# A change to a kernel

A Trainium2 kernel in raw Bass. Each change is traced through the code before it is run; then its result is given, and at the end why.

## The inputs

From the reference program:

~~~python
kernel_name = 'mk_audio_tower_d2_tok_audfeat4096_r4_3700bc'
~~~

The reference program's inputs, by name, type and shape:

~~~text
x: float32 [16, 64, 2048]
L0_tok_conv_in_w: float32 [128, 64, 7]
L0_tok_dw_w: float32 [128, 1, 5]
L0_tok_dw_b: float32 [128]
L0_tok_pw_w: float32 [128, 128, 1]
L0_tok_gn1_w: float32 [128]
L0_tok_gn1_b: float32 [128]
L0_tok_gn2_w: float32 [128]
L0_tok_gn2_b: float32 [128]
L0_attn_Wq: float32 [4096, 1024]
L0_attn_Wk: float32 [1024, 1024]
L0_attn_Wv: float32 [1024, 1024]
L0_attn_Wo: float32 [1024, 4096]
L0_ffn_route_w: float32 [8, 1024]
L0_ffn_A: float32 [8, 16, 1024]
L0_ffn_Bw: float32 [8, 1024, 16]
L1_ffn_W: float32 [1024, 1024]
L1_ffn_b: float32 [1024]
L1_ffn_Wq: float32 [256, 1024]
L1_ffn_Wk: float32 [256, 1024]
L1_ffn_A: float32 [8, 16, 1024]
L1_ffn_Bm: float32 [8, 1024, 16]
~~~

## The kernel

This version passes the check below. Parts that the changes do not touch are left out, as marked.

~~~python
from contextlib import ExitStack
from dataclasses import dataclass
import concourse.bass as bass
from concourse import mybir
F32 = mybir.dt.float32
F32R = mybir.dt.float32r
I32 = mybir.dt.int32
ALU = mybir.AluOpType
ACT = mybir.ActivationFunctionType
AX = mybir.AxisListType
P = 128
NB = 16
# ... lines 13 to 26 left out
        self.engine, self.sem, self.base, self.n = engine, sem, base, 0
# ... lines 28 to 41 left out
def landing(nc, ctx, name, shape):
    with nc.sbuf_tensor(f"{name}_raw", shape, F32) as raw:
        pass
    return raw, ctx.enter_context(nc.sbuf_tensor(name, shape, F32R))
# ... lines 46 to 53 left out
def after(engine, sem, count):
    if not early(count, 1):
        engine.wait_ge(sem, count + 1)
# ... lines 57 to 85 left out
class QuarterRows:
    LINKS = 3 * QB + 1 + RSQRT_LINKS + 1
    UNITS = 2 * QB
    def __init__(self, nc, ctx, h, ident):
        def sb(n, shape, dt=F32):
            return ctx.enter_context(nc.sbuf_tensor(f"qr_{n}", shape, dt))
        def sem(n):
            return ctx.enter_context(nc.semaphore(f"qr_{n}"))
# ... lines 94 to 102 left out
        self.normed = sem("normed")
        self.turned = sem("turned")
        self.hi_done, self.lo_done = sem("xhi_done"), sem("xlo_done")
        prime(nc, [self.norm, self.normed, self.turned, self.hi_done, self.lo_done])
# ... lines 107 to 120 left out
    def normalize(self, act, qt, b):
# ... lines 122 to 124 left out
        act.activation(self.xn[b % 2][:, :], row(self.h, qt * QB + b), ACT.Identity,
                       bias=self.shift[:, b:b + 1], scale=self.rstd[:, b:b + 1]).then_inc(self.normed, 1)
    def turn(self, pe, qt, banks, *batches):
        for b in batches:
            after(pe, self.normed, qt * QB + b + 1)
            for c in range(2):
                if b > 0:
                    after(pe, self.lo_done, qt * self.UNITS + 2 * b + c - 1)
# ... lines 133 to 142 left out
    def low(self, dve, qt, banks, b):
        for c in range(2):
            after(dve, self.hi_done, qt * self.UNITS + 2 * b + c + 1)
            tiles, cols = slice(c * KT // 2, (c + 1) * KT // 2), slice(b * P, (b + 1) * P)
            dve.tensor_tensor(self.x_lo[:, tiles, cols], banks[:, c, :].rearrange("p (k t) -> p k t", t=P),
                              self.x_hi[:, tiles, cols].bitcast(F32), ALU.subtract).then_inc(self.lo_done, 1)
def conv_stage(nc, h, ident, ones_mean, x, conv_w, dw_w, chan, pw_wT, rows, w_stage):
# ... lines 150 to 155 left out
    with ExitStack() as ctx:
        def sb(name, shape, dt=F32):
            return ctx.enter_context(nc.sbuf_tensor(name, shape, dt))
        def sem(name):
            return ctx.enter_context(nc.semaphore(name))
# ... lines 161 to 442 left out
def attention_stage(nc, h, ident, w_o, rope, rows, w_stage, next_rstd, next_shift):
    ROPED = TILES - 1
    with ExitStack() as ctx:
        def sb(name, shape, dt=F32):
            return ctx.enter_context(nc.sbuf_tensor(name, shape, dt))
        def sem(name):
            return ctx.enter_context(nc.semaphore(name))
        def psum(name):
            return ctx.enter_context(nc.psum_tensor(name, [P, BANK], F32))
# ... lines 452 to 488 left out
        out_mm, added = sem("at_out_mm"), sem("at_added")
        prime(nc, [whi_done, wlo_done, wohi_done, wolo_done, ahead,
                   proj_done, roped, vT_done, rope_mul, v_turned, vhi_done, vlo_done, sc_done, top_done, ntop_done,
                   exp_done, rtotal_done, probs_done, pT_mm, phi_done, plo_done, ov_mm, ohi_done, olo_done, out_mm, added])
# ... lines 493 to 529 left out
        with nc.Block() as block:
# ... lines 531 to 558 left out
            def _(act):
# ... lines 560 to 564 left out
                def split_o(s, r):
                    act.wait_ge(o_staged[r % 2], (s * (HEADS // 2) + r // 2 + 1) * 16)
                    if r == 0:
                        after(act, out_mm, s * QB)
# ... lines 569 to 582 left out
                def o_split(n):
                    after(act, ov_mm, n + 1)
                    after(act, out_mm, n)
# ... lines 586 to 653 left out
            def _(dve):
# ... lines 655 to 706 left out
                def add(qt, n, b, nxt):
                    after(dve, out_mm, n + 1)
# ... lines 709 to 711 left out
                def step(qt, g, par, att, nxt, turn):
# ... lines 713 to 800 left out
                    if turn_next:
                        after(dve, rows.normed, (qt + 1) * QB)
# ... lines 803 to 811 left out
            def _(pe):
                def project(qt, s, g, j):
                    after(pe, wlo_done, tile_at(s, j) + 1)
                    if j == 0:
                        after(pe, rows.lo_done, (qt + 1) * rows.UNITS)
# ... lines 817 to 850 left out
                def outputs(s, n, b, nxt):
# ... lines 852 to 866 left out
                    last.then_inc(out_mm, 1)
# ... lines 868 to 912 left out
class Weight:
    CHUNK = 1024
    def __init__(self, nc, ctx, name, src, hi=None):
# ... lines 916 to 921 left out
        self.lo_done = ctx.enter_context(nc.semaphore(f"{name}_lo_done"))
# ... lines 923 to 934 left out
    def low(self, e, chunks):
        for c in chunks:
            e.wait_ge(self.hi_done, c + 1)
            cols = self.cols(c)
            e.tensor_tensor(self.lo[:, cols], self.raw[:, cols], self.hi[:, cols].bitcast(F32), ALU.subtract)\
             .then_inc(self.lo_done, 1)
# ... lines 941 to 968 left out
class RowTables:
    def __init__(self, nc, ctx):
        def table(n):
            return ctx.enter_context(nc.sbuf_tensor(f"rt_{n}", [P, NB], F32))
        self.rstd, self.shift, self.gain = table("rstd"), table("shift"), table("gain")
        self.scale, self.bias = table("scale"), table("bias")
class TileStats:
    AFTER = 1 + RSQRT_LINKS + 1
    def __init__(self, nc, ctx, name, h, st=None, ring=NB):
        def sb(n, shape):
            return ctx.enter_context(nc.sbuf_tensor(f"{name}_{n}", shape, F32))
# ... lines 980 to 1009 left out
class MixtureRows:
    LINKS = 3 + RSQRT_LINKS + 1
    def __init__(self, nc, ctx, h, ident, shared, tp, rstd, shift):
        def sem(n):
            return ctx.enter_context(nc.semaphore(f"mx_{n}"))
# ... lines 1015 to 1022 left out
        self.norm, self.normed, self.turned, self.hi_done = sem("norm"), sem("normed"), sem("turned"), sem("xhi_done")
        self.sems = [self.norm, self.normed, self.turned, self.hi_done]
# ... lines 1025 to 1044 left out
    def normalize(self, act, t):
# ... lines 1046 to 1048 left out
        act.activation(self.xn, self.h[:, t, :], ACT.Identity, bias=self.all_shift[:, t:t + 1],
                       scale=self.all_rstd[:, t:t + 1]).then_inc(self.normed, 1)
    def turn(self, pe, t):
        after(pe, self.normed, t + 1)
# ... lines 1053 to 1084 left out
class Signals:
    def __init__(self, nc, ctx, name):
        def sem(n):
            return ctx.enter_context(nc.semaphore(f"{name}_{n}"))
        self.normed, self.turned, self.hi_done, self.lo_done = (sem(n) for n in ("normed", "turned", "xhi", "xlo"))
        self.q_done, self.ka_done, self.gate, self.exp_done = (sem(n) for n in ("q", "ka", "gate", "exp"))
        self.wh_done, self.wt_mm, self.wthi_done, self.wtlo_done = (sem(n) for n in ("wh", "wt_mm", "wthi", "wtlo"))
        self.out_mm = sem("out_mm")
        self.all = [self.normed, self.turned, self.hi_done, self.lo_done, self.q_done, self.ka_done, self.gate,
                    self.exp_done, self.wh_done, self.wt_mm, self.wthi_done, self.wtlo_done, self.out_mm]
class Final:
    SC = float(DK) ** -0.5
    GATE_LINKS = 6
    def __init__(self, nc, ctx, h, ident, shared, tp, ka, qp, out, w, qka, bm, tables):
        def sem(name):
            return ctx.enter_context(nc.semaphore(f"fn_{name}"))
# ... lines 1101 to 1118 left out
    def normalize(self, act, s, t):
        after(act, s.turned, t)
        act.activation(self.xn, row(self.h, t), ACT.Identity, bias=self.tables.bias[:, bass.ds(t, 1)],
                       scale=self.tables.scale[:, bass.ds(t, 1)]).then_inc(s.normed, 1)
    def turn(self, pe, s, t):
        after(pe, s.normed, t + 1)
        after(pe, s.lo_done, t)
# ... lines 1126 to 1129 left out
    def high(self, act, s, t, par):
        after(act, s.turned, t + 1)
        after(act, s.out_mm, t - 1)
        act.copy(self.x_hi[par], self.tp[:, :, :].rearrange("p a (k t) -> p (a k) t", t=P)).then_inc(s.hi_done, 1)
    def low(self, dve, s, t, par):
        after(dve, s.hi_done, t + 1)
        dve.tensor_tensor(self.x_lo[par], self.tp[:, :, :].rearrange("p a (k t) -> p (a k) t", t=P),
                          self.x_hi[par].bitcast(F32), ALU.subtract).then_inc(s.lo_done, 1)
# ... lines 1138 to 1147 left out
    def queries(self, pe, s, t, par):
        after(pe, s.lo_done, t + 1)
# ... lines 1150 to 1159 left out
    def corrections(self, pe, s, t, par):
# ... lines 1161 to 1167 left out
        mm.then_inc(s.out_mm, 1)
# ... lines 1169 to 1205 left out
    def add(self, dve, t, par):
        after(dve, self.sig.out_mm, t + 1)
# ... lines 1208 to 1276 left out
def delay_average(nc, held, ctx, h, ident, f_dram, g_dram, lags, rstd, shift, turn_banks, product_banks):
    def sb(name, shape, dt=F32):
        return ctx.enter_context(nc.sbuf_tensor(name, shape, dt))
# ... lines 1280 to 1292 left out
    S = len(TURNS)
# ... lines 1294 to 1296 left out
        ins().then_inc(done, 1)
    def sync(sp):
        sp.dma_start(fwd[:, :, :].rearrange("p k n -> p (k n)"), f_dram).then_inc(tables, 16)
        sp.dma_start(inv[:, :, :].rearrange("p k n -> p (k n)"), g_dram).then_inc(tables, 16)
        sp.dma_start(lag_row[:, :], lags).then_inc(tables, 16)
    def scalar(act):
        act.wait_ge(cleared, 1)
        with act.Fori(0, NB) as t:
            turn(act, t, "xn", lambda: act.activation(
                xn[:, :], row(h, t), ACT.Identity,
                bias=shift[:, bass.ds(t, 1)], scale=rstd[:, bass.ds(t, 1)]))
            turn(act, t, "xT", lambda: act.copy(xT[:, :, :], tp[:, :, :]))
            turn(act, t, "x_spectrum", lambda: act.copy(xs[:, :, :], mm[:, :, :]))
            turn(act, t, "powerT", lambda: act.copy(xT[:, 0:5, :], tp[:, 0:5, :]))
            turn(act, t, "corr", lambda: act.copy(corr[:, :], mm[:, :, :].rearrange("p a n -> p (a n)")))
            turn(act, t, "exp", lambda: act.activation(
                weights[:, 0:TOP_K], best[:, 0:TOP_K], ACT.Exp, bias=minus[:, :], accum_out=total[:, :]))
            turn(act, t, "wT", lambda: act.copy(xT[:, :, :], tp[:, :, :]))
            turn(act, t, "w_spectrum", lambda: act.copy(ws[:, :, :], mm[:, :, :]))
            turn(act, t, "aT", lambda: act.copy(xT[:, :, :], tp[:, :, :]))
    def vector(dve):
        dve.wait_ge(tables, 48)
        dve.memset(power[:, KT // 2, :], 0.0).then_inc(cleared, 1)
        def product(out, a, b):
            return lambda: dve.tensor_tensor(out, a, b, ALU.mult)
        with dve.Fori(0, NB) as t:
            turn(dve, t, "re2", product(sq[:, 0, :], xs[:, 0, :], xs[:, 0, :]))
            turn(dve, t, "im2", product(sq[:, 1, :], xs[:, 1, :], xs[:, 1, :]))
            turn(dve, t, "power", lambda: dve.tensor_tensor(flat[:, 0:HALF], sq[:, 0, :], sq[:, 1, :], ALU.add))
            turn(dve, t, "power_0", lambda: dve.tensor_copy(flat[:, 0:1], sq[:, 0, 0:1]))
            turn(dve, t, "power_512", lambda: dve.tensor_copy(flat[:, HALF:HALF + 1], sq[:, 1, 0:1]))
            after(dve, done, t * S + TURNS.index("best"))
            dve.memset(dummy[:, :], 0.0)
            dve.max(best[:, :], corr[:, :]).then_inc(done, 1)
            after(dve, done, t * S + TURNS.index("at"))
            dve.memset(dummy[:, :], 0.0)
            dve.max_index(at[:, :], best[:, :], corr[:, :]).then_inc(done, 1)
            turn(dve, t, "at_f", lambda: dve.tensor_copy(at_f[:, :], at[:, :]))
            turn(dve, t, "minus", lambda: dve.tensor_scalar(minus[:, :], best[:, 0:1], -1.0, None, ALU.mult))
            turn(dve, t, "rtotal", lambda: dve.reciprocal(rtotal[:, :], total[:, :]))
            turn(dve, t, "weights", lambda: dve.tensor_scalar(
                weights[:, 0:TOP_K], weights[:, 0:TOP_K], rtotal[:, :], None, ALU.mult))
            for j in range(TOP_K):
                dst = spread if j == 0 else one
                turn(dve, t, "spread_0" if j == 0 else f"one_{j}", lambda: dve.tensor_scalar(
                    dst[:, :], lag_row[:, :], at_f[:, j:j + 1], weights[:, j:j + 1], ALU.is_equal, ALU.mult))
                if j:
                    turn(dve, t, f"spread_{j}", lambda: dve.tensor_tensor(
                        spread[:, :], spread[:, :], one[:, :], ALU.add))
            turn(dve, t, "rr", product(sq[:, 0, :], xs[:, 0, :], ws[:, 0, :]))
            turn(dve, t, "ii", product(sq[:, 1, :], xs[:, 1, :], ws[:, 1, :]))
            turn(dve, t, "re", lambda: dve.tensor_tensor(am[:, 0, :], sq[:, 0, :], sq[:, 1, :], ALU.add))
            turn(dve, t, "ir", product(sq[:, 0, :], xs[:, 1, :], ws[:, 0, :]))
            turn(dve, t, "ri", product(sq[:, 1, :], xs[:, 0, :], ws[:, 1, :]))
            turn(dve, t, "im", lambda: dve.tensor_tensor(am[:, 1, :], sq[:, 0, :], sq[:, 1, :], ALU.subtract))
            turn(dve, t, "re_0", product(am[:, 0, 0:1], xs[:, 0, 0:1], ws[:, 0, 0:1]))
            turn(dve, t, "re_512", product(am[:, 1, 0:1], xs[:, 1, 0:1], ws[:, 1, 0:1]))
            turn(dve, t, "added", lambda: dve.tensor_tensor(
                row(h, t), row(h, t), mm[:, :, :].rearrange("p a n -> p (a n)"), ALU.add))
    def tensor(pe):
        pe.wait_ge(tables, 48)
        def turned(t, name, src, tiles):
            after(pe, done, t * S + TURNS.index(name))
            for k in range(tiles):
                last = pe.transpose(tp[:, k, :], src[:, k * P:(k + 1) * P], ident[:, :])
            last.then_inc(done, 1)
        def transform(t, name, table, tiles):
            after(pe, done, t * S + TURNS.index(name))
            for c in range(2):
                for k in range(tiles):
                    last = pe.matmul(mm[:, c, :], xT[:, k, :], table[:, k, c * BANK:(c + 1) * BANK],
                                     start=(k == 0), stop=(k == tiles - 1))
            last.then_inc(done, 1)
        with pe.Fori(0, NB) as t:
            turned(t, "x_turned", xn, KT)
            transform(t, "x_dft", fwd, KT)
            turned(t, "power_turned", flat, KT // 2 + 1)
            transform(t, "corr_mm", inv, KT // 2 + 1)
            turned(t, "w_turned", spread, KT)
            transform(t, "w_dft", fwd, KT)
# ... lines 1377 to 1383 stand in the diff
    dft_fwd, dft_inv, lag_cos, lags = delay
    w_t, qka_t, bm_t, bias = final
    with ExitStack() as ctx:
        def sb(name, shape, dt=F32):
            return ctx.enter_context(nc.sbuf_tensor(name, shape, dt))
        def sem(name):
            return ctx.enter_context(nc.semaphore(name))
        tp = ctx.enter_context(nc.psum_tensor("ls_tp", [P, 2, BANK], F32))
        pjb = ctx.enter_context(nc.psum_tensor("ls_pj", [P, BANK], F32))
        fp = ctx.enter_context(nc.psum_tensor("ls_fp", [P, BANK], F32))
        out = ctx.enter_context(nc.psum_tensor("ls_out0", [P, 2, BANK], F32))
        ri = ctx.enter_context(nc.psum_tensor("ls_out1", [P, 2, BANK], F32))
        pj, wt = pjb[:, 0:ROUTED], fp[:, 0:P]
        to = RowTables(nc, ctx)
        flag = ctx.enter_context(nc.sbuf_tensor("dl_flag", [1, 1], I32))
        with ExitStack() as lent:
            average = delay_average(nc, ctx, lent, h, ident, dft_fwd, dft_inv, lags, to.rstd, to.shift, tp, out)
            spare = TileStats(nc, lent, "dl", h)
        shared = Shared(nc, ctx)
        w = Weight(nc, ctx, "fn_w", w_t, hi=shared.f32r(0, KT * L))
        qka = Weight(nc, ctx, "fn_qka", qka_t)
        bm = Weight(nc, ctx, "fn_bm", bm_t)
        tables = ScreenTables(nc, ctx, dft_fwd, lag_cos, shared, w.raw)
        fin = Final(nc, ctx, h, ident, shared, tp, pjb, fp, (out, ri), w, qka, bm, to)
        s = fin.sig
        rows = MixtureRows(nc, ctx, h, ident, shared, tp, rstd, shift)
        f_hi, c_hi = tables.f_hi, tables.c_hi
        x_hi = [shared.f32r(at, KT // 2 * QT).rearrange("p (k t) -> p k t", t=QT) for at in (Shared.SX0, Shared.SX1)]
        spectra = shared.f32(Shared.SPECTRA, 3 * BANK).rearrange("p (a n) -> p a n", n=BANK)
        power = shared.f32r(Shared.SPECTRA, 2 * BANK).rearrange("p (a n) -> p a n", n=BANK)
        b, ar = shared.f32(Shared.B, L), shared.f32(Shared.AR, KT * ROUTED)
        folded = [shared.f32(Shared.FOLD + i * HALF, HALF) for i in range(2)]
        wh = shared.f32(Shared.WH, ER)
        wt_sb = [shared.f32(at, P) for at in (Shared.WT0, Shared.WT1)]
        small = shared.f32(Shared.ROUTE, 64)
        logits, best, weight, numbers = (small[:, 8 * n:8 * n + EXPERTS] for n in (0, 1, 3, 4))
        at = small[:, 16:24].bitcast(mybir.dt.uint32)
        atf = small[:, 40:41]
        stats = TileStats(nc, ctx, "ts", h, st=shared.f32(Shared.TILE_ST, GROUP * 12), ring=GROUP)
        most, least, zero_lag, lead = (sb(f"sc_{n}", [P, NB]) for n in ("most", "least", "zero", "lead"))
        bound = sb("sc_bound", [P, 2])
        bound_row = sb("sc_bound_row", [1, 2])
        ar_in, b_in, numbers_in = sem("mx_ar_in"), sem("mx_b_in"), sem("mx_numbers_in")
        pj_done, route = sem("mx_pj_done"), sem("mx_route")
        wh_done, wt_mm, wt_done = sem("mx_wh_done"), sem("mx_wt_mm"), sem("mx_wt_done")
        out_mm, added = sem("mx_out_mm"), sem("mx_added")
        fold_done, turned, hi_done = sem("sc_fold_done"), sem("sc_turned"), sem("sc_hi_done")
        spectrum, squared, powered = sem("sc_spectrum"), sem("sc_squared"), sem("sc_powered")
        corr_mm, topped, leads, bound_mm = sem("sc_corr_mm"), sem("sc_topped"), sem("sc_leads"), sem("sc_bound_mm")
        reloaded, restored, split_hi, split_lo = sem("dl_again"), sem("dl_chain"), sem("dl_high"), sem("dl_low")
        prime(nc, rows.sems + fin.sems + [average.done, pj_done, route, wh_done, wt_mm, wt_done, out_mm, added])
        ROUTE_LINKS = 5
        LAST = NB - 1
        EARLY = 2 * QB
        TABLED = 2 * stats.AFTER + 5
        LEAD_LINKS = 5
        FLAGGED = LEAD_LINKS + 3
        SPLIT = ((qka, range(qka.chunks)), (bm, range(bm.chunks)), (w, range(w.chunks)))
        SPLITS = qka.chunks + bm.chunks + w.chunks
        def units_of(t):
            q, i = divmod(t, QB)
            return [(q - 1, i - 2)] if i >= 2 and q >= 1 else []
        HIGH_AT = {4: (qka, 0), 5: (qka, 1), 6: (qka, 2), 7: (qka, 3), 8: (qka, 4), 9: (bm, 0)}
        def unchanged(e):
            e.wait_ge(leads, FLAGGED)
            return e.value_load(flag[0:1, 0:1], min_val=0, max_val=1)
        with nc.Block() as block:
            @block.sync
            def _(sp):
                sp.dma_start(ar, a_route).then_inc(ar_in, 16)
                sp.dma_start(numbers, experts).then_inc(numbers_in, 16)
                sp.dma_start(b, bw).then_inc(b_in, 16)
                tables.load(sp)
                qka.load(sp)
                bm.load(sp)
                sp.wait_ge(tables.rounded, tables.ROUNDS)
                w.load(sp)
                with sp.If(unchanged(sp) < 1):
                    for c in range(w.chunks):
                        sp.wait_ge(w.landed[c], 16)
                    after(sp, s.out_mm, 1)
                    after(sp, s.normed, 3)
                    after(sp, s.lo_done, 2)
# ... lines 1467 to 1489 left out
            def _(act):
# ... lines 1491 to 1507 left out
                for t in range(NB):
# ... lines 1509 to 1524 left out
                    if t >= 2:
                        after(act, out_mm, t - 1)
# ... lines 1527 to 1532 left out
                after(act, out_mm, NB)
# ... lines 1534 to 1564 left out
            def _(dve):
# ... lines 1566 to 1583 left out
                def add(t):
                    after(dve, out_mm, t + 1)
# ... lines 1586 to 1608 left out
                    stats.normalizer(dve, link, these, lead[:, these], to.scale, to.bias)
                    link(dve.tensor_tensor(to.scale[:, these], to.scale[:, these], gain, ALU.mult))
                    link(dve.tensor_tensor(to.bias[:, these], to.bias[:, these], gain, ALU.mult))
                chain = Links(dve, stats.chain, 0)
                first, second = slice(0, EARLY), slice(EARLY, NB)
                for t in range(NB):
                    route_of(t)
                    if 1 <= t <= GROUP:
                        rows.last_stats(dve, t - 1)
                    if t:
                        add(t - 1)
                        fold(t - 1)
                        stats.take(dve, t - 1)
                    if t >= 3:
                        stats.aggregate(dve, t - 3)
                    if t >= 9 and t % QB == 1:
                        tops(t // QB - 2)
                    if t == EARLY + 3:
                        own(first, chain)
                    if t == EARLY + 4:
                        next_ones(first, chain)
                        assert chain.n == TABLED
                add(LAST)
                fold(LAST)
                fin.low(dve, s, 0, 0)
                tops(QUARTERS - 2)
                stats.take(dve, LAST)
                for t in range(NB - 3, NB):
                    stats.aggregate(dve, t)
                w.low(dve, (0, 1, 2, 3))
                own(second, chain)
                w.low(dve, (4, 5, 6, 7))
                tops(QUARTERS - 1)
                fin.scores(dve, s, 0)
                link = Links(dve, leads, 0)
                dve.wait_ge(topped, QUARTERS)
                link(dve.scalar_tensor_tensor(out=lead[:, :], in0=least[:, :], scalar=-1.0, in1=most[:, :],
                                              op0=ALU.mult, op1=ALU.max))
                link(dve.scalar_tensor_tensor(out=lead[:, :], in0=lead[:, :], scalar=-1.0, in1=zero_lag[:, :],
                                              op0=ALU.mult, op1=ALU.subtract))
                link(dve.tensor_tensor(lead[:, :], lead[:, :], to.rstd[:, :], ALU.mult))
                link(dve.tensor_tensor(lead[:, :], lead[:, :], to.rstd[:, :], ALU.mult))
                dve.tensor_reduce(bound[:, 0:1], lead[:, :], AX.X, ALU.min)
                link(dve.tensor_reduce(bound[:, 1:2], lead[:, :], AX.X, ALU.max))
                LEADS = link.n
                fin.weigh(dve, s, 0)
                fin.low(dve, s, 1, 1)
                dve.wait_ge(bound_mm, 1)
                dve.tensor_reduce(bound_row[:, 0:1], ri[0:1, 0, 0:P], AX.X, ALU.min)
                link(dve.tensor_reduce(bound_row[:, 1:2], ri[0:1, 0, P:2 * P], AX.X, ALU.max))
                link(dve.tensor_scalar(bound_row[:, 1:2], bound_row[:, 1:2], MOST, None, ALU.is_le))
                link(dve.tensor_scalar(flag[:, :], bound_row[:, 0:1], NO_WEIGHT, bound_row[:, 1:2], ALU.is_ge, ALU.mult))
                assert LEADS == LEAD_LINKS
                assert link.n == FLAGGED
                fin.weights_low(dve, s, 0)
                next_ones(second, chain)
                with dve.If(unchanged(dve) < 1):
                    average.vector(dve)
                    after(dve, average.done, average.turns)
                    link = Links(dve, restored, 0)
                    for t in range(NB):
                        spare.take(dve, t, link)
                    for t in range(NB):
                        dve.memset(spare.dummy[:, :], 0.0)
                        link(dve.bn_aggr(spare.mv[:, t, :], spare.of(t)))
                    spare.normalizer(dve, link, slice(0, NB), spare.mv[:, :, 1], to.scale, to.bias)
                    link(dve.memset(to.gain[:, :], 1.0))
                    link(dve.memset(to.shift[:, :], 0.0))
                    assert link.n == 2 * NB + stats.AFTER + 2
                    n = 0
                    for which, chunks in SPLIT:
                        for c in chunks:
                            n += 1
                            dve.wait_ge(split_hi, n)
                            cols = which.cols(c)
                            dve.tensor_tensor(which.lo[:, cols], which.raw[:, cols], which.hi[:, cols].bitcast(F32),
                                              ALU.subtract).then_inc(split_lo, 1)
                    r = fin.again
                    fin.low(dve, r, 0, 0)
                    fin.scores(dve, r, 0)
# ... lines 1689 to 1694 stand in the diff
                def outputs(t):
                    after(pe, wt_done, t + 1)
                    after(pe, added, t)
                    for c in range(2):
                        mm = pe.matmul(out[:, c, :], wt_sb[t % 2], b[:, c * BANK:(c + 1) * BANK],
                                       start=True, stop=True)
                    mm.then_inc(out_mm, 1)
                def turn(t):
                    pe.wait_ge(fold_done, t + 1)
                    after(pe, wt_done, min(t + 2, NB))
                    if t == LAST:
                        pe.wait_ge(hi_done, t)
                    for k in range(KT // 2):
                        cols = slice(k * P, (k + 1) * P)
                        last = pe.transpose(fp[:, cols], folded[t % 2][:, cols], ident[:, :])
                    last.then_inc(turned, 1)
                def dft(q, u, banks):
                    pe.wait_ge(hi_done, (q + 1) * QB)
                    if banks is out:
                        after(pe, added, NB)
                    elif q == QUARTERS - 1:
                        pe.wait_ge(topped, q)
                    elif u:
                        pe.wait_ge(squared, q * FT + u)
                    elif q:
                        pe.wait_ge(topped, q)
                    for part in range(2):
                        for k in range(KT // 2):
                            last = pe.matmul(banks[:, part, :], f_hi[:, k, part, u * P:(u + 1) * P], x_hi[q % 2][:, k, :],
                                             start=(k == 0), stop=(k == KT // 2 - 1))
                    last.then_inc(spectrum, 1)
                def correlate(q):
                    pe.wait_ge(powered, (q + 1) * FT)
                    corr = ri[:, :, :].rearrange("p a (b n) -> p (a b) n", n=LAGS)
                    for b in range(QB):
                        for u in range(FT):
                            last = pe.matmul(corr[:, b, :], power[:, u, b * P:(b + 1) * P], c_hi[:, u, :],
                                             start=(u == 0), stop=(u == FT - 1))
                    last.then_inc(corr_mm, 1)
                rows.turn(pe, 0)
                pe.wait_ge(ar_in, 16)
                for t in range(NB):
                    after(pe, rows.hi_done, t + 1)
                    after(pe, wh_done, t)
                    for k in range(KT):
                        mm = pe.matmul(pj, rows.x[t % 2][:, k, :], ar[:, k * ROUTED:(k + 1) * ROUTED],
                                       start=(k == 0), stop=(k == KT - 1))
                    mm.then_inc(pj_done, 1)
                    if t >= 2:
                        turn(t - 2)
                    if t + 1 < NB:
                        rows.turn(pe, t + 1)
                    if t == 1:
                        pe.wait_ge(b_in, 16)
                    if t:
                        outputs(t - 1)
                    if t == QB + 2:
                        pe.wait_ge(tables.rounded, tables.ROUNDS)
                    for q, u in units_of(t):
                        dft(q, u, ri)
                    if t >= 2 * QB and t % QB == 0:
                        correlate(t // QB - 2)
                    after(pe, wh_done, t + 1)
                    after(pe, wt_done, t)
                    if t >= 2:
                        pe.wait_ge(hi_done, t - 1)
                    pe.transpose(wt, wh, ident[:, :]).then_inc(wt_mm, 1)
                fin.turn(pe, s, 0)
                outputs(LAST)
                correlate(QUARTERS - 2)
                turn(LAST - 1)
                turn(LAST)
                dft(QUARTERS - 1, 0, out)
                dft(QUARTERS - 1, 1, ri)
                pe.wait_ge(qka.lo_done, qka.chunks)
                fin.queries(pe, s, 0, 0)
                fin.keys(pe, s, 0, 0)
                fin.turn(pe, s, 1)
                correlate(QUARTERS - 1)
                pe.wait_ge(squared, QUARTERS * FT)
                fin.base(pe, 0, 0, split=w.lo_done)
                fin.base(pe, 0, 1)
                pe.wait_ge(leads, LEAD_LINKS)
                pe.wait_ge(topped, QUARTERS)
                for c in range(2):
                    last = pe.transpose(ri[0:1, 0, c * P:(c + 1) * P], bound[:, c:c + 1], ident[:, :])
                last.then_inc(bound_mm, 1)
                fin.turn_weights(pe, s, 0)
                pe.wait_ge(bm.lo_done, bm.chunks)
                fin.corrections(pe, s, 0, 0)
                with pe.If(unchanged(pe) > 0):
                    fin.tensor(pe)
                with pe.Else():
                    average.tensor(pe)
                    pe.wait_ge(split_lo, SPLITS)
                    r = fin.again
                    fin.turn(pe, r, 0)
                    fin.queries(pe, r, 0, 0)
                    fin.keys(pe, r, 0, 0)
                    fin.turn(pe, r, 1)
                    fin.base(pe, 0, 0)
# ... lines 1796 to 1801 stand in the diff
    with ExitStack() as ctx:
        h = ctx.enter_context(nc.sbuf_tensor("h", [P, NB, L], F32))
        ident = ctx.enter_context(nc.sbuf_tensor("ident", [P, P], F32))
        ones_mean = ctx.enter_context(nc.sbuf_tensor("ones_mean", [P, P], F32))
        setup_constants(nc, ctx, ident, ones_mean)
        rstd, shift = (ctx.enter_context(nc.sbuf_tensor(n, [P, NB], F32)) for n in ("rstd", "shift"))
        with ExitStack() as inner:
            rows = QuarterRows(nc, inner, h, ident)
            w_stage = WeightStage(nc, inner, w_qkv)
            conv_stage(nc, h, ident, ones_mean, x, conv_w, dw_w, chan, pw_t, rows, w_stage)
            attention_stage(nc, h, ident, w_o, rope, rows, w_stage, rstd, shift)
        last_stages(nc, h, ident, rstd, shift, (a_route, bw, experts), (dft_fwd, dft_inv, lag_cos, lags),
                    (w_t, qka_t, bm_t, bias), out)
def _layout(a):
    import numpy as np
    def flat(m):
        return np.ascontiguousarray(m)
    def moving(w):
        return flat(w.reshape(w.shape[0], KT, P).transpose(2, 1, 0).reshape(P, KT * w.shape[0]))
    def head_tiles(w):
        n = w.shape[0] // P
        return w.reshape(n, P, KT, P).transpose(0, 3, 2, 1).reshape(n, P, L)
    def packed(m):
        return flat(m.reshape(-1, P, m.shape[1]).transpose(1, 0, 2).reshape(P, -1).astype(np.float32))
    taps = np.zeros((P, C_IN, 2 * PAIRS), np.float32)
    taps[:, :, :TAPS] = a["L0_tok_conv_in_w"]
    q = head_tiles(a["L0_attn_Wq"]).reshape(KV, HEADS, P, L)
    k, v = (head_tiles(a[f"L0_attn_{n}"])[:, None] for n in ("Wk", "Wv"))
    inv_freq = (1.0 / np.power(np.float32(500000.0), np.arange(0, D, 2, dtype=np.float32) / np.float32(D)))
    angle = np.arange(P, dtype=np.float32)[:, None] * inv_freq.astype(np.float32)[None]
    angle = np.concatenate([angle, angle], 1).astype(np.float64).T
    turn = np.sin(angle)
    turn[D // 2:] *= -1.0
    n = np.arange(L)
    w = 2 * np.pi * (n[:, None] * n[None, :] % L) / L
    cos, sin = np.cos(w), np.sin(w)
    fwd = np.concatenate([cos[:, :HALF], cos[:, HALF:HALF + 1], -sin[:, 1:HALF]], 1)
    twice = np.where(n[:HALF, None] == 0, 1.0, 2.0)
    inv = np.concatenate([cos[:HALF] * twice, cos[HALF:HALF + 1], -2 * sin[1:HALF]], 0) / L
    def all_rows(r):
        return flat(np.broadcast_to(r, (P, r.shape[0])))
    return {
        "x": flat(a["x"]),
        "conv_w": flat(taps.reshape(P, C_IN, PAIRS, 2).transpose(3, 1, 2, 0).reshape(P, PAIRS * P)),
        "dw_w": flat(a["L0_tok_dw_w"].reshape(P, DW)),
        "chan": flat(np.stack([a[f"L0_tok_{m}"] for m in ("dw_b", "gn1_w", "gn1_b", "gn2_w", "gn2_b")], 1)),
        "pw_t": flat(a["L0_tok_pw_w"][:, :, 0].T),
        "w_qkv": flat(np.concatenate([k, v, q], 1)),
        "w_o": flat(a["L0_attn_Wo"].T.reshape(KV, HEADS, D, L)),
        "rope": flat(np.stack([np.cos(angle), turn], 1).astype(np.float32)),
        "a_route": moving(np.concatenate([a["L0_ffn_A"].reshape(ER, L), a["L0_ffn_route_w"]], 0)),
        "bw": flat(a["L0_ffn_Bw"].transpose(0, 2, 1).reshape(ER, L)),
        "experts": all_rows(np.arange(EXPERTS, dtype=np.float32)),
        "dft_fwd": packed(fwd),
        "dft_inv": packed(inv),
        "lag_cos": packed(inv[:HALF, 1:HALF + 1][np.r_[0:HALF:2, 1:HALF:2]]),
        "lags": all_rows(np.arange(L, dtype=np.float32)),
        "w_t": moving(a["L1_ffn_W"]),
        "qka_t": moving(np.concatenate([a["L1_ffn_Wq"], a["L1_ffn_Wk"], a["L1_ffn_A"].reshape(ER, L)], 0)),
        "bm_t": flat(a["L1_ffn_Bm"].transpose(0, 2, 1).reshape(ER, L)),
        "bias": all_rows(a["L1_ffn_b"]),
    }
def kernel(**inputs):
    import numpy as _np
    import concourse.bacc as _bacc
    from concourse import mybir as _mybir
    from concourse.bass_utils import run_bass_kernel_spmd as _run
    nc = _bacc.Bacc("TRN2", target_bir_lowering=False, num_devices=1)
    arrays, args = {}, []
    for name, a in _layout({k: _np.asarray(v) for k, v in inputs.items()}).items():
        arrays[f"in_{name}_dram"] = a
        args.append(nc.dram_tensor(f"in_{name}_dram", a.shape, _mybir.dt.from_np(a.dtype), kind="ExternalInput").ap())
    out = nc.dram_tensor("out_dram", (NB, P, L), _mybir.dt.float32, kind="ExternalOutput").ap()
    audio_tower(nc, *args, out)
    r = _run(nc, [arrays], core_ids=[0])
    return r.results[0]["out_dram"]
~~~

## The check

Each version is built for the chip and then run in the instruction-level simulator with its race detector on. The run must end, and the outputs must be finite and agree with the reference within bounds. A version can fail by a data race, a semaphore race, a deadlock, NaN or inf, wrong values, a read of memory that it has not written, or a refusal by the build. The simulator fills memory that was never written with NaN and refuses most reads of bytes that still belong to an earlier tile. The race detector takes semaphore waits and drains, with what follows from them, as order. Queue order serves between TensorE's matmuls and transposes, except in the row-tile case below; on another engine it does not order a compute instruction's write after an earlier compute instruction's read, whatever the distance. It also counts as data races, when nothing orders them, two engines on one PSUM bank and 32-partition quadrant, reads included; two matmuls from different row tiles of one tiling mode into one bank and quadrant; and two Pool instructions in which different Q7 cores both read or both write the same 16 partitions, the cores being counted from each operand's start partition. A wait on an engine's compute instruction covers its earlier compute instructions. Most reads of SBUF or PSUM bytes last written under another tensor's name are refused, padding included.

## Change 1, to the kernel above

~~~diff
--- before.py
+++ after.py
@@ -1377,7 +1377,7 @@
             turned(t, "a_turned", am[:, :, :].rearrange("p a n -> p (a n)"), KT)
             transform(t, "agg", inv, KT)
     return Average(sync, scalar, vector, tensor, done, NB * S)
-NO_WEIGHT = 150.0
+NO_WEIGHT = 3000.0
 MOST = 4096.0
 def last_stages(nc, h, ident, rstd, shift, mixture, delay, final, out_dram):
     a_route, bw, experts = mixture
@@ -1689,6 +1689,7 @@
                     fin.weigh(dve, r, 0)
                     fin.low(dve, r, 1, 1)
                     fin.weights_low(dve, r, 0)
+                    after(dve, r.out_mm, 1)
                 fin.vector(dve)
             @block.tensor
             def _(pe):
@@ -1796,6 +1797,8 @@
                     fin.base(pe, 0, 1)
                     fin.turn_weights(pe, r, 0)
                     fin.corrections(pe, r, 0, 0)
+                    after(pe, r.lo_done, 2)
+                    after(pe, r.normed, 3)
                     fin.tensor(pe)
 def audio_tower(nc, x, conv_w, dw_w, chan, pw_t, w_qkv, w_o, rope, a_route, bw, experts, dft_fwd, dft_inv,
                 lag_cos, lags, w_t, qka_t, bm_t, bias, out):
~~~

### Trace

1. The diff by hunk.
   - `NO_WEIGHT` goes from 150.0 to 3000.0. It feeds only the printed `flag` computation (`op0` is_ge on `bound_row[:, 0:1]`).
   - The DVE fallback gains `after(dve, r.out_mm, 1)` between `fin.weights_low(dve, r, 0)` and `fin.vector(dve)`.
   - The PE Else arm gains `after(pe, r.lo_done, 2)` and `after(pe, r.normed, 3)` before `fin.tensor(pe)`.
   - No buffer, bank or shape changes.

2. Which branch runs? `lead` is (zero lag minus the largest absolute other lag), multiplied by `to.rstd` twice. The zero-lag correlation of a row is its sum of squares, so after normalization it is near L = 1024. The lead is then at most about 1024, which is under 3000 for ordinary rows. The is_ge yields 0, and `flag` = 0 * (0 or 1) = 0. Every engine using `unchanged` reads the same flag after `leads` reaches `FLAGGED` = 8. DVE and SP take `If(... < 1)`, and PE takes Else. The previously skipped fallback is now live.

3. Does the fallback compute the same function? The printed program per tile runs forward DFT, power, inverse DFT, `max`, `max_index`, Exp with `minus` as bias, a division by `total`, weights spread over lags, and a second transform product added to `h`. With a lead of hundreds, the exponentials off lag 0 vanish, so the result is the row itself, the same as the fast path assumes. With fp32 transforms the values stay close. The five-tile read of `flat` spans 640 columns. Columns 0..511 come from `power`, column 512 from `power_512`, and the tail from the memset signalled by `cleared`. The wrong-value suspicion finds no support.

4. `after` waits for count + 1 on primed semaphores. Is `r` primed? `prime` gets `fin.sems`. Its definition is left out, so membership of `again` cannot be read. The existing `fin.queries(pe, r, 0, 0)` uses `after(pe, s.lo_done, t + 1)` with `r`, a convention the fallback shares.

5. DVE wait: `r.out_mm >= 2`. PE increments `r.out_mm` once in `fin.corrections(pe, r, 0, 0)`, which precedes PE's own new waits. Its inputs come from `weights_low(dve, r, 0)`, already issued before the DVE wait. 1 + 1 = 2, and no cycle forms.

6. PE wait on `r.lo_done >= 3`. DVE issues `fin.low(dve, r, 0, 0)` and `fin.low(dve, r, 1, 1)`, both before its new wait. 1 + 2 = 3, reached. `low(1)` needs `r.hi_done` 3, from ACT after `fin.turn(pe, r, 1)`, which PE has issued already.

7. PE wait on `r.normed >= 4` needs three normalizations by ACT under `r`. Those ACT lines are left out. Printed evidence: SP waits `after(sp, s.normed, 3)` before the reload, so the fast prologue makes three. Tile 2's normalization needs `after(act, s.turned, 2)`, met by two `r` turns. Nothing printed makes it depend on the PE loop.

8. Why the waits matter: `fin.add` waits on `self.sig.out_mm`, that is `s`, already 2 from the first pass. Without an `r` wait, DVE's `add(0)` could read `out` while the second corrections write it, a PSUM conflict. The new DVE wait covers it. Likewise the loop's `turn(2)` would wait on `s.normed` 3 and `s.lo_done` 2, both stale. For its read of `xn` and its overwrite of `tp` the two PE waits repeat an order that `corrections` already has from its wait on `weights_low(dve, r, 0)`.

9. Is a stale `s` wait left on ACT? `high(2)` has `after(act, s.out_mm, 1)`, which is stale, and writes `x_hi[0]`, read by the `r` pass for tile 0. But it also waits `s.turned` 3, incremented only by the loop's `turn(2)`. PE issues that after the `r` corrections, and a wait on an engine's compute instruction covers its earlier compute instructions. `normalize(3)` waits on the same increment. Both are ordered.

10. Fallback entry: can average overwrite Shared bytes PE still reads in the first corrections? `average.vector` starts with `dve.wait_ge(tables, 48)`, and SP waits `after(sp, s.out_mm, 1)` in its branch, ahead of the omitted lines. ACT waits `cleared`, PE waits `tables`. At exit, PE waits `split_lo` for all `SPLITS`, behind DVE's `average.done` wait, so `out` and `tp` are free before `base` and `turn`.

11. Weighing: the diff forces the slow branch and adds the DVE handoff wait it needs. The riskiest new access is DVE's `add(0)` read of `out`, closed by `after(dve, r.out_mm, 1)`. Next is `turn(2)`, already ordered by the wait of `corrections` on `weights_low(dve, r, 0)`, which the two PE waits only repeat. The remaining risk is in unprinted ACT and SP lines: a hang if `r.normed` stopped at two normalizations, or a race there. The forecast is a pass.

Verdict before the run: it passes the check (chance of passing: 73 in 100).

### Result

The version passed the check.

## Why change 1 passed

A near version failed with a data race:

~~~text
PsumBankConflict: PSUM bank conflict (core 0): DVE READ(ls_out0) and the earlier PE WRITE(ls_out0) both use PSUM bank 4, partitions 0-31, and nothing orders them: the earlier instruction is PE instruction #12273 and engine DVE is only synchronized with PE instructions through #12270.
Prior Instruction I-15803 :  PE Matmult out=[dt.float32@ls_out0_set:[[1024, 128], [1, 512]]] in=[dt.float32r@fn_bm_hi_set:[[1024, 128], [1, 512]], dt.float32r@shared_set+15104:[[15232, 128], [1, 128]]] start_tensor_calc=False stop_tensor_calc=True tile_size=(128, 128) tile_position=(0, 0) 
[cut]
~~~

From that version to this one:

~~~diff
--- before.py
+++ after.py
@@ -1690,4 +1690,5 @@
                     fin.low(dve, r, 1, 1)
                     fin.weights_low(dve, r, 0)
+                    after(dve, r.out_mm, 1)
                 fin.vector(dve)
             @block.tensor
@@ -1797,4 +1798,6 @@
                     fin.turn_weights(pe, r, 0)
                     fin.corrections(pe, r, 0, 0)
+                    after(pe, r.lo_done, 2)
+                    after(pe, r.normed, 3)
                     fin.tensor(pe)
 def audio_tower(nc, x, conv_w, dw_w, chan, pw_t, w_qkv, w_o, rope, a_route, bw, experts, dft_fwd, dft_inv,
~~~

`NO_WEIGHT = 3000.0` sends the run into the fallback: a row's lead is about 1024 at most if the left-out lines scale it as step 2 supposes, so `flag` becomes 0. The three lines of the repair stand only in the fallback arms, and they removed the race, so the near version ran there. There the prologue is repeated under `fin.again`, while `fin.add` still waits on `self.sig.out_mm`. That semaphore already stands at 2 (primed 1, plus one from the first `fin.corrections(pe, s, 0, 0)`), so `after(dve, self.sig.out_mm, t + 1)` with t = 0 passes at once and orders nothing against the second corrections.

The line that removes the reported race is `after(dve, r.out_mm, 1)`, which the near version lacks. That version also lacks the two PE waits, but the message reports no fault that they would close. Its message names PE writing `ls_out0` from `fn_bm_hi`, a corrections matmul, and a DVE read of the same bank and partitions. DVE had synchronized with PE only through #12270, short of #12273. The DVE read is likely `fin.add` of tile 0, since the message names no function. With the wait, DVE goes on only after `mm.then_inc(s.out_mm, 1)` of the `r` pass.

The rule comes from the message and from the Trainium skill's PSUM page: two engines on one bank and quadrant must be ordered. On a chip the near version risks `PSUM_COLLISION` and wrong data (not run).

The trace in hindsight. Step 8 decided it: it found `s` "already 2 from the first pass" and named the DVE read of `out` against the second corrections, which matches the bank and the two engines in the near version's message. Step 5's count of 1 + 1 = 2 holds.

One detail of step 3 is inexact: column 0 of `flat` does not keep its value from `power`, because `power_0` then replaces it with `sq[:, 0, 0:1]`. This does not change the verdict, and no other printed-code step is false. Step 2's "zero lag minus the largest absolute other lag" is a guess: the printed link computes `lead * -1.0 - zero_lag`, which gives that only if the left-out `tops` stores the zero lag negated. Steps 4, 7 and 10 rest partly on left-out `fin.sems`, ACT and SP lines. The pass settles, for the simulator, the doubts over priming and a hang at `r.normed`.

To carry over. When a change makes a branch live that repeats a prologue under second semaphores, check each later wait on the first set: if the first pass already met it and nothing else orders the access, end the branch with a wait on the second set.
